# A change to a kernel

A Trainium2 kernel in raw Bass. Each change is traced through the code before it is run; then its result is given, and at the end why.

## The inputs

From the reference program:

~~~python
kernel_name = 'mk_macaron_d1_jaxref_r8_90b18b'
~~~

The reference program's inputs, by name, type and shape:

~~~text
L0_attn_x: float32 [4, 1024, 128]
L0_attn_w_qkv: float32 [384, 128]
L0_attn_w_proj: float32 [128, 128]
L0_attn_b_proj: float32 [128]
L0_attn_rel_bias_table: float32 [32, 16]
L0_ffn_ln1_w: float32 [128]
L0_ffn_ln1_b: float32 [128]
L0_ffn_w_qkv: float32 [128, 384]
L0_ffn_w_proj: float32 [128, 128]
L0_ffn_ln2_w: float32 [128]
L0_ffn_ln2_b: float32 [128]
L0_ffn_gate_w: float32 [128, 8]
L0_ffn_gate_b: float32 [8]
L0_ffn_w1: float32 [8, 128, 512]
L0_ffn_w2: float32 [8, 512, 128]
~~~

## The kernel

This version passes the check below. Parts that the changes do not touch are left out, as marked.

~~~python
from contextlib import ExitStack
import numpy as np
import concourse.bass as bass
from concourse import mybir
F32 = mybir.dt.float32
BF16 = mybir.dt.bfloat16
I32 = mybir.dt.int32
ALU = mybir.AluOpType
ACT = mybir.ActivationFunctionType
AX = mybir.AxisListType
P = 128
B, N, C, H = 4, 1024, 128, 16
D = C // H
TILES = B * N // P
GROUPS = TILES // 4
QUADS = H // 4
UNITS = B * QUADS
KT = N // P
HALF = 512
# ... lines 20 to 27 stand in the diff
MT = TILES + E - 1
# ... lines 29 to 40 stand in the diff
MAX_JOB = 10
class Core:
    def sem(self, name):
        self.used += 1
        return self.pool[self.used - 1]
    def clear(self, nc):
        first, count = self.pool[0].num, self.used
        assert [s.num for s in self.pool] == list(range(first, first + SEMAPHORES))
        with nc.Block() as block:
            @block.gpsimd
            def _(pool):
                pool.sem_clear(range(first, first + count))
        self.used = 0
def build(nc, x, out, w, consts):
    with ExitStack() as ctx:
        def sb(name, shape, dt=F32):
            return ctx.enter_context(nc.sbuf_tensor(name, shape, dt))
        def dram(name, shape, dt=F32):
            return nc.dram_tensor(name, shape, dt, kind="Internal").ap()
        k = Core()
        k.w, k.consts = w, consts
        k.pool = [ctx.enter_context(nc.semaphore(f"signal{i}")) for i in range(SEMAPHORES)]
        k.used = 0
        k.passed = ctx.enter_context(nc.semaphore("passed"))
        k.indirect = {n: [ctx.enter_context(nc.semaphore(f"{s}{n}")) for s in ("scattered", "gathered")]
# ... lines 66 to 68 left out
        k.heads = sb("heads_tokens", [P, TILES, C])
        k.zn = sb("normed_tokens", [P, TILES, C])
        k.ident = sb("ident", [P, P])
        k.minus_half = sb("minus_half", [P, 4])
# ... lines 73 to 80 stand in the diff
        k.max_dram = dram("neg_max", [16, 3, P], BF16)
        k.far_dram = dram("far_rows", [FAR_ROWS, H, N], BF16)
        k.strip_dram = dram("bias_by_rel", [H, RELS], BF16)
        k.near_dram = dram("bias_reversed", [3, H, RELS], BF16)
        k.strips = dram("bias_strips", [QUADS, P, 4, STRIP], BF16)
        k.nears = dram("bias_near", [QUADS, P, 4, 3, NEAR], BF16)
# ... lines 87 to 89 left out
        for n, mid in enumerate((False, True, False)):
            wt = w["mid"] if mid else w["ffn"]
            with ExitStack() as scope:
                k.sb = lambda name, shape, dt=F32, n=n, scope=scope: scope.enter_context(
                    nc.sbuf_tensor(f"{name}_{n}", shape, dt))
                phase_project(nc, k, n, wt, mid)
            with ExitStack() as scope:
                k.sb = lambda name, shape, dt=F32, n=n, scope=scope: scope.enter_context(
                    nc.sbuf_tensor(f"{name}_{n}", shape, dt))
                phase_attention(nc, k, n, mid)
            with ExitStack() as scope:
                k.sb = lambda name, shape, dt=F32, n=n, scope=scope: scope.enter_context(
                    nc.sbuf_tensor(f"{name}_{n}", shape, dt))
                if mid:
# ... lines 104 to 109 left out
def phase_init(nc, k, x):
    c = k.consts
    loaded, prep = k.sem("init_loaded"), k.sem("init_prep")
    zeroed, bias_mm, bias_sb = k.sem("init_zero"), k.sem("bias_mm"), k.sem("bias_sb")
    chain, stored, steps_in = k.sem("bias_chain"), k.sem("init_stored"), k.sem("steps_rows_in")
    by_rel, expanded = k.sem("bias_by_rel"), k.sem("bias_expanded")
    with (
        nc.sbuf_tensor("zeros", [P, 2048], F32) as zeros,
        nc.sbuf_tensor("onehot", [BUCKETS, 2, RELS], F32) as onehot,
        nc.sbuf_tensor("table", [BUCKETS, H], F32) as table,
        nc.sbuf_tensor("bias", [H, 2, RELS], F32) as bias,
        nc.sbuf_tensor("bias_rest", [H, RELS], F32) as rest,
        nc.sbuf_tensor("bias_parts", [H, 4, RELS], BF16) as parts,
        nc.sbuf_tensor("far_parts", [H, 3, P], BF16) as far,
        nc.sbuf_tensor("steps", [FAR_ROWS, N], F32) as steps,
        nc.sbuf_tensor("steps_b", [FAR_ROWS, N], BF16) as steps_b,
        nc.Block() as block,
    ):
        @block.sync
        def _(sp):
            sp.dma_start(onehot[:, :, :], c["onehot"]).then_inc(loaded, 16)
            sp.dma_start(table[:, :], c["table"]).then_inc(loaded, 16)
            sp.dma_start(steps[:, :], c["steps"]).then_inc(loaded, 16)
            sp.dma_start(k.ident[:, :], c["ident"]).then_inc(loaded, 16)
            sp.dma_start(k.x[:, :, :], x.rearrange("b (t p) c -> p (b t) c", p=P)).then_inc(loaded, 16)
            sp.wait_ge(prep, 1)
            for t in range(0, MT, 13):
                sp.dma_start(k.sorted.rearrange("(t p) c -> p t c", p=P)[:, t:t + 13, :],
                             zeros[:, 0:13 * C].rearrange("p (t c) -> p t c", c=C)).then_inc(stored, 16)
            sp.dma_start(k.far_dram.rearrange("r h n -> (r h) n")[0:P, :],
                         zeros[:, 0:N // 2].bitcast(BF16)).then_inc(zeroed, 16)
            sp.dma_start(k.far_dram.rearrange("r h n -> (r h) n")[P:2 * P, :],
                         zeros[:, 0:N // 2].bitcast(BF16)).then_inc(zeroed, 16)
            sp.dma_start(k.far_dram.rearrange("r h n -> (r h) n")[2 * P:FAR_ROWS * H, :],
                         zeros[0:FAR_ROWS * H - 2 * P, 0:N // 2].bitcast(BF16)).then_inc(zeroed, 16)
            sp.wait_ge(prep, 2)
            sp.dma_start(k.strip_dram, parts[:, 3, :]).then_inc(by_rel, 16)
            for s in range(3):
                sp.dma_start(k.near_dram[s], parts[:, s, :]).then_inc(by_rel, 16)
            sp.wait_ge(by_rel, 4 * 16)
            for q in range(QUADS):
                sp.dma_start(k.strips[q].rearrange("p j c -> j p c"), bass.AP(
                    k.strip_dram.tensor, q * 4 * RELS + P,
# ... lines 153 to 168 stand in the diff
            sp.wait_ge(expanded, QUADS * 4 * 16)
        @block.tensor
        def _(pe):
            pe.wait_ge(loaded, 5 * 16)
            for o in range(2):
                for n in range(RELS // 512):
                    bank = k.psum[(o * 4 + n) % 4]
                    if o * 4 + n >= 4:
                        pe.wait_ge(bias_sb, o * 4 + n - 3)
                    pe.matmul(bank[0:H, :], table[:, :], onehot[:, o, n * 512:(n + 1) * 512],
                              start=True, stop=True).then_inc(bias_mm, 1)
        @block.scalar
        def _(act):
            for o in range(2):
                for n in range(RELS // 512):
                    act.wait_ge(bias_mm, o * 4 + n + 1)
                    act.activation(bias[:, o, n * 512:(n + 1) * 512], k.psum[(o * 4 + n) % 4][0:H, :],
                                   ACT.Copy).then_inc(bias_sb, 1)
        @block.vector
        def _(dve):
            links = [0]
            def link(instruction):
                links[0] += 1
                instruction.then_inc(chain, 1)
                dve.wait_ge(chain, links[0])
            dve.memset(zeros[:, :], 0.0).then_inc(prep, 1)
# ... lines 195 to 200 stand in the diff
            link(dve.tensor_copy(rest[:, 0:1], bias[:, 0, 0:1]))
            link(dve.tensor_scalar(bias[:, :, :], bias[:, :, :], rest[:, 0:1], None, op0=ALU.subtract))
            link(dve.tensor_copy(parts[:, 3, :], bias[:, 0, :]))
            link(dve.tensor_copy(parts[:, 0, :], bias[:, 1, :]))
            link(dve.tensor_tensor(rest[:, :], bias[:, 1, :], parts[:, 0, :], op=ALU.subtract))
            link(dve.tensor_copy(parts[:, 1, :], rest[:, :]))
            link(dve.tensor_tensor(rest[:, :], rest[:, :], parts[:, 1, :], op=ALU.subtract))
            link(dve.tensor_copy(parts[:, 2, :], rest[:, :]))
            for s in range(3):
                last = dve.tensor_copy(far[:, s, :], parts[:, s, 1:2].to_broadcast([H, P]))
            last.then_inc(prep, 1)
    k.clear(nc)
def phase_project(nc, k, n, wt, mid):
    sem = lambda name: k.sem(f"{name}{n}")
    weights_in, stats, rstd_ready = sem("p_weights"), sem("p_stats"), sem("p_rstd")
    link_sem, normed, turned, turned_sb = sem("p_chain"), sem("p_normed"), sem("p_turned"), sem("p_turned_sb")
    projected, copied, high, rest_ready = sem("p_projected"), sem("p_copied"), sem("p_high"), sem("p_rest")
    middle, split, resid = sem("p_middle"), sem("p_split"), sem("p_resid")
    stored = [sem(f"p_stored{p}") for p in range(2)]
    pads, shifted = sem("p_pads"), sem("p_shifted")
    wq = k.sb("w_qkv", [P, 3, C])
# ... lines 222 to 227 left out
    yt = [k.sb(f"p_yt{p}", [P, 512]) for p in range(2)]
    qk = [k.sb(f"p_qk{p}", [P, 2, 512]) for p in range(2)]
    rest = [k.sb(f"p_rest{p}", [P, 2, 512]) for p in range(2)]
    part = [k.sb(f"p_part{p}", [P, 3, 2, 512], BF16) for p in range(2)]
    vp = [k.sb(f"p_v{p}", [P, 4, H, VW]) for p in range(2)]
    norms = 1 if mid else 2
    dmas = 2 * PARTS + 1
    links = 2 * norms - 1
    with nc.Block() as block:
        @block.sync
        def _(sp):
            sp.dma_start(wq[:, :, :], wt["qkv"]).then_inc(weights_in, 16)
            if mid:
# ... lines 241 to 243 left out
            with sp.Fori(0, GROUPS // 2) as i:
                for p in range(2):
                    g = i * 2 + p
                    half = bass.ds(p * 512, 512)
                    sp.wait_ge(split, g + 1)
                    sp.sem_inc(k.passed, 1)
                    for r in range(PARTS):
                        sp.dma_start(k.q_dram[bass.ds(i, 1), r * D:(r + 1) * D, :, half].rearrange(
                            "o d h n -> (o d h) n"), part[p][:, SPLIT_Q[r], 0, :]).then_inc(stored[p], 16)
                        sp.dma_start(k.k_dram[bass.ds(i, 1), r * D:(r + 1) * D, :, half].rearrange(
                            "o d h n -> (o d h) n"), part[p][:, SPLIT_K[r], 1, :]).then_inc(stored[p], 16)
                    sp.dma_start(k.v_dram[bass.ds(i, 1), p * 4:p * 4 + 4, :, :].rearrange(
                        "o t p v -> p (o t) v"), vp[p][:, :, :, :].rearrange("p t h v -> p t (h v)")
                    ).then_inc(stored[p], 16)
            for p in range(2):
                sp.wait_ge(stored[p], GROUPS // 2 * dmas * 16)
            sp.wait_ge(weights_in, 32)
        @block.gpsimd
# ... lines 262 to 267 stand in the diff
            pool.wait_ge(weights_in, 32)
            with pool.Fori(0, GROUPS // 2) as i:
                for p in range(2):
                    g = i * 2 + p
                    for s in range(norms):
                        pool.wait_ge(stats, g * norms + s + 1)
                        pool.sem_inc(k.passed, 1)
# ... lines 275 to 279 left out
                    if mid:
                        for t in range(4):
                            pool.tensor_tensor(k.z[:, bass.ds(g * 4 + t, 1), :].rearrange("p o c -> p (o c)"),
                                               k.x[:, bass.ds(g * 4 + t, 1), :].rearrange("p o c -> p (o c)"),
                                               b_proj[:, :], op=ALU.add).then_inc(resid, 1)
        @block.vector
        def _(dve):
            def norm(g, p, s, src, dst, first):
                for t in range(4):
                    last = dve.bn_stats(st[p][:, t, :], src(t))
                last.then_inc(link_sem, 1)
                dve.wait_ge(link_sem, g * links + (0 if first else 2) + 1)
                dve.sem_inc(k.passed, 1)
                for t in range(4):
                    last = dve.bn_aggr(mv[p][:, t, :], st[p][:, t, :])
                last.then_inc(stats, 1)
                dve.wait_ge(rstd_ready, g * norms + s + 1)
                dve.wait_ge(stats, g * norms + s + 1)
                for t in range(4):
                    last = dve.tensor_scalar(dst(t), src(t), mv[p][:, t, 0:1], rstd[p][:, t:t + 1],
                                             op0=ALU.subtract, op1=ALU.mult)
                return last
            with dve.Fori(0, GROUPS // 2) as i:
                for p in range(2):
                    g = i * 2 + p
                    x_tile = lambda t: k.x[:, bass.ds(g * 4 + t, 1), :].rearrange("p o c -> p (o c)")
                    z_tile = lambda t: k.z[:, bass.ds(g * 4 + t, 1), :].rearrange("p o c -> p (o c)")
                    yn_tile = lambda t: yn[p][:, t, :]
                    if mid:
                        norm(g, p, 0, x_tile, yn_tile, True).then_inc(normed, 1)
                    else:
                        norm(g, p, 0, x_tile, z_tile, True).then_inc(link_sem, 1)
                        dve.wait_ge(link_sem, g * links + 2)
                        dve.sem_inc(k.passed, 1)
                        norm(g, p, 1, z_tile, yn_tile, False).then_inc(normed, 1)
                    dve.wait_ge(high, g + 1)
                    dve.tensor_tensor(rest[p][:, :, :], qk[p][:, :, :], part[p][:, 0, :, :],
                                      op=ALU.subtract).then_inc(rest_ready, 1)
                    dve.wait_ge(middle, g + 1)
                    dve.tensor_tensor(part[p][:, 2, :, :], rest[p][:, :, :], part[p][:, 1, :, :],
                                      op=ALU.subtract).then_inc(split, 1)
        @block.tensor
        def _(pe):
            with pe.Fori(0, GROUPS // 2) as i:
# ... lines 324 to 330 stand in the diff
                        last = pe.transpose(bank_t[:, t * P:(t + 1) * P], yn[p][:, t, :], k.ident[:, :])
                    last.then_inc(turned, 1)
# ... lines 333 to 339 stand in the diff
                                         wq[:, 2, :], start=True, stop=True)
                    last.then_inc(projected, 1)
        @block.scalar
        def _(act):
            act.wait_ge(weights_in, 32)
            act.wait_ge(pads, 4)
            with act.Fori(0, GROUPS // 2) as i:
                for p in range(2):
                    g = i * 2 + p
                    act.wait_ge(turned, g + 1)
                    if mid:
                        act.activation(yt[p][:, :], k.psum[2 * p][:, :], ACT.Copy).then_inc(turned_sb, 1)
                    else:
# ... lines 353 to 360 stand in the diff
                    act.activation(vp[p][:, :, :, 0:D],
                                   k.psum[2 * p + 1][:, :].rearrange("p (t h d) -> p t h d", t=4, d=D),
                                   ACT.Copy)
                    act.wait_ge(rest_ready, g + 1)
                    act.activation(part[p][:, 1, :, :], rest[p][:, :, :], ACT.Copy).then_inc(middle, 1)
    k.clear(nc)
def unit_schedule():
    order, max_mm = [], 0
    for s in range(EXP_STEPS):
        half, at = divmod(s, EXP_STEPS // 2)
        if at == HEADS_JOB:
            order.append(("heads", half))
        if at == MAX_JOB:
# ... lines 374 to 390 stand in the diff
    heads_sb, heads_turned, recips, heads_out = sem("a_heads_sb"), sem("a_heads_turned"), sem("a_recips"), sem("a_heads_out")
# ... lines 392 to 398 stand in the diff
    recip = k.sb("recip", [P, 4, 4])
    ident_b = k.sb("ident_b", [P, P], BF16)
# ... lines 401 to 439 stand in the diff
        sp.wait_ge(max_parts, u * 2 + half + 1)
        sp.sem_inc(k.passed, 1)
# ... lines 442 to 454 stand in the diff
        base = u * 6 + half * 3
        pool.wait_ge(max_read, u * 2 + half + 1)
        if not (isinstance(u, int) and u * 2 + half == 0):
            pool.wait_ge(max_rows, (u * 2 + half) * 64)
            pool.sem_inc(k.passed, 1)
        pool.tensor_copy(neg_parts[:, 0, :], neg[:, :]).then_inc(pool_chain, 1)
        pool.wait_ge(pool_chain, base + 1)
        pool.tensor_tensor(neg_rest[:, :], neg[:, :], neg_parts[:, 0, :], op=ALU.subtract).then_inc(pool_chain, 1)
        pool.wait_ge(pool_chain, base + 2)
        pool.sem_inc(k.passed, 1)
        pool.tensor_copy(neg_parts[:, 1, :], neg_rest[:, :]).then_inc(pool_chain, 1)
# ... lines 466 to 510 stand in the diff
            dve.wait_ge(max_parts, u * 2 + half)
        dve.tensor_scalar(neg[:, :], misc[0:16, 0:P], -1.0, None, op0=ALU.mult).then_inc(max_read, 1)
# ... lines 513 to 535 stand in the diff
    def pe_pv(pe, u, p, half, kt):
        pe.wait_ge(exps, u * EXP_STEPS + (half * KT + kt) * 4 + 4)
        if kt == 0 and not (isinstance(u, int) and u * 2 + half == 0):
            pe.wait_ge(heads_sb, u * 2 + half)
        pe.wait_ge(id_b_ready, 1)
        for j in range(4):
            last = pe.matmul(heads_bank[32 * j:32 * j + VW, :], k.vst[p][:, kt, j * VW:(j + 1) * VW],
                             probs[:, (kt % 2) * 4 + j, :], start=kt == 0, stop=kt == KT - 1)
        last.then_inc(pv, 1)
    def pe_heads(pe, hh):
        pe.wait_ge(heads_sb, hh + 1)
        pe.wait_ge(max_read, min(hh + 2, 2 * UNITS) if isinstance(hh, int) else hh + 2)
        pe.wait_ge(id_b_ready, 1)
        for t in range(4):
            last = pe.transpose(misc[:, t * P:(t + 1) * P], heads_t[:, t * P:(t + 1) * P], k.ident[:, :])
        last.then_inc(heads_turned, 1)
    def dve_heads(dve, hh, tile0, quad):
        turned = misc[:, :].rearrange("p (t j d) -> p t j d", t=4, d=VW)
# ... lines 554 to 556 left out
        dve.tensor_tensor(k.heads[:, bass.ds(tile0, 4), bass.ds(quad * (4 * D), 4 * D)].rearrange(
            "p t (j d) -> p t j d", d=D), turned[:, :, :, 0:D],
            recip[:, :, :].unsqueeze(3).to_broadcast([P, 4, 4, D]), op=ALU.mult).then_inc(heads_out, 1)
    def act_exp(act, u, s):
        half, rest = divmod(s, EXP_STEPS // 2)
        kt, j = divmod(rest, 4)
# ... lines 563 to 569 stand in the diff
            act.wait_ge(heads_turned, hh)
        act.activation(heads_t[:, :], heads_bank[:, :], ACT.Copy).then_inc(heads_sb, 1)
    order = unit_schedule()
    def prev_place(u, half):
        pu, ph = (u, 0) if half else (u - 1, 1)
        return (pu // QUADS) * KT + ph * 4, pu % QUADS
    def pe_unit(pe, u, p, first, last):
        for kind, v in order:
            if kind == "exp":
                pe_exp(pe, u, p, v)
                half, kt = divmod(v // 4, KT)
                if v % 4 == 3 and kt > 0:
                    pe_pv(pe, u, p, half, kt - 1)
                if v % 32 == 1 and half == 1:
                    pe_pv(pe, u, p, 0, KT - 1)
                elif v % 32 == 1 and not first:
                    pe_pv(pe, u - 1, 1 - p, 1, KT - 1)
            elif kind == "max" and not last:
                pe_max(pe, u + 1, 1 - p, v)
            elif kind == "heads" and not (first and v == 0):
                pe_heads(pe, u * 2 + v - 1)
            elif kind == "turn_max":
                if v == 0:
                    pe_turn_max(pe, u, 1, p)
                elif not last:
# ... lines 595 to 602 stand in the diff
            elif kind == "turn_max":
                if v == 0:
                    dve_turn_max(dve, u, 1)
                elif not last:
                    dve_turn_max(dve, u + 1, 0)
    def act_unit(act, u, first):
        for s in range(EXP_STEPS):
            if s % 32 == 4 and not (first and s == 4):
                act_heads(act, u * 2 + s // 32 - 1)
            act_exp(act, u, s)
    def sp_unit(sp, u, p, last):
        if not last:
            if not (isinstance(u, int) and u == 0):
                sp.wait_ge(pv, u * (2 * KT))
                sp.sem_inc(k.passed, 1)
# ... lines 618 to 633 left out
    with nc.Block() as block:
        @block.sync
        def _(sp):
            load_unit(sp, 0, 0)
            carry_max(sp, 0, 0, 0)
            units(sp, lambda u, p, first, last: sp_unit(sp, u, p, last))
        @block.gpsimd
        def _(pool):
            pool_parts(pool, 0, 0)
            units(pool, lambda u, p, first, last: pool_unit(pool, u, last))
        @block.scalar
        def _(act):
            act.activation(ident_b[:, :], k.ident[:, :], ACT.Copy).then_inc(id_b_ready, 1)
            units(act, lambda u, p, first, last: act_unit(act, u, first))
# ... lines 648 to 656 stand in the diff
            pe.wait_ge(heads_out, UNITS * 2 - 1)
            pe_heads(pe, UNITS * 2 - 1)
        @block.vector
# ... lines 660 to 666 stand in the diff
    k.clear(nc)
def phase_output(nc, k, n, wt, moe):
    pair = lambda name: [k.sem(f"{name}{n}_{p}") for p in range(2)]
    weights_in = k.sem("o_weights")
# ... lines 671 to 691 left out
    def group(t, g):
        return t[:, bass.ds(g * 4, 4), :]
    with nc.Block() as block:
# ... lines 695 to 703 left out
        def _(pool):
            with pool.Fori(0, GROUPS // 2) as i:
                for p in range(2):
                    g = i * 2 + p
                    pool.wait_ge(turned[p], i)
                    pool.sem_inc(k.passed, 1)
                    pool.tensor_copy(hs[p][:, :, :], group(k.heads, g)).then_inc(heads_in[p], 1)
                    if moe:
                        pool.wait_ge(stats[p], i + 1)
                        pool.sem_inc(k.passed, 1)
# ... lines 714 to 719 left out
                        pool.sem_inc(k.passed, 1)
                        pool.tensor_copy(group(k.zn, g), zs[p][:, :, :]).then_inc(kept[p], 1)
        @block.tensor
        def _(pe):
            with pe.Fori(0, GROUPS // 2) as i:
                for p in range(2):
                    bank_t, bank_o = k.psum[p], k.psum[2 + p]
# ... lines 727 to 751 left out
        def _(act):
            act.wait_ge(weights_in, n_weights * 16)
            with act.Fori(0, GROUPS // 2) as i:
                for p in range(2):
                    act.wait_ge(turned[p], i + 1)
                    act.activation(ht[p][:, :], k.psum[p][:, :], ACT.Copy).then_inc(turned_sb[p], 1)
                    if moe:
                        act.wait_ge(turned_n[p], i + 1)
                        act.activation(zt[p][:, :], k.psum[p][:, :], ACT.Identity, bias=aff[:, 1:2],
                                       scale=aff[:, 0:1]).then_inc(normed_t[p], 1)
        @block.vector
        def _(dve):
            with dve.Fori(0, GROUPS // 2) as i:
                for p in range(2):
                    g = i * 2 + p
                    dve.wait_ge(projected[p], i + 1)
                    bank = k.psum[2 + p]
# ... lines 769 to 776 left out
                    dve.sem_inc(k.passed, 1)
# ... lines 778 to 781 left out
                    dve.sem_inc(k.passed, 1)
# ... lines 783 to 801 left out
def phase_route(nc, k, n, route):
    consts_in, chain = k.sem("r_consts"), k.sem("r_chain")
    chosen, counted = k.sem("r_chosen"), k.sem("r_counted")
    route.rows = k.sb("rows", [P, TILES], I32)
    route.expert = k.sb("tile_expert", [1, MT], I32)
    tri = k.sb("before", [P, P])
# ... lines 808 to 813 left out
    through = k.sb("through", [P, TILES, E])
# ... lines 815 to 820 left out
    with nc.Block() as block:
# ... lines 822 to 835 left out
        def _(dve):
            links = [0]
            def link(instruction):
                links[0] += 1
                instruction.then_inc(chain, 1)
                dve.wait_ge(chain, links[0])
# ... lines 842 to 848 left out
            link(dve.tensor_tensor(rank[:, :, :], rank[:, :, :], per_expert(down, TILES), op=ALU.mult))
            link(dve.reduce_max(best[:, :], rank[:, :, :], AX.X))
# ... lines 851 to 854 left out
            for e in range(E):
                link(dve.tensor_tensor_scan(through[:, :, e], zero[:, :], total[:, :, e], 0.0,
                                            op0=ALU.add, op1=ALU.add))
            link(dve.tensor_tensor(over[:, :, :], through[:, TILES - 1, :].unsqueeze(2).to_broadcast([P, E, TILES]),
                                   bounds[:, :].unsqueeze(1).to_broadcast([P, E, TILES]), op=ALU.is_gt))
            link(dve.reduce_sum(tiles[:, :], over[:, :, :], AX.X))
            link(dve.tensor_tensor_scan(ends[:, :], zero[:, 0:E], tiles[:, :], 0.0, op0=ALU.add, op1=ALU.add))
            link(dve.tensor_tensor(starts[:, :], ends[:, :], tiles[:, :], op=ALU.subtract))
            link(dve.tensor_scalar(starts[:, :], starts[:, :], float(P), None, op0=ALU.mult))
            link(dve.tensor_tensor(place[:, :, :], through[:, :, :], total, op=ALU.subtract))
            link(dve.tensor_tensor(place[:, :, :], place[:, :, :],
                                   before_bank[:, 0:TILES * E].rearrange("p (t e) -> p t e", e=E), op=ALU.add))
            link(dve.tensor_tensor(place[:, :, :], place[:, :, :], per_expert(starts, TILES), op=ALU.add))
            link(dve.tensor_tensor(place[:, :, :], place[:, :, :], hot[:, :, :], op=ALU.mult))
            link(dve.reduce_sum(best[:, :], place[:, :, :], AX.X))
            link(dve.tensor_copy(route.rows[:, :], best[:, :]))
            link(dve.tensor_tensor(later[:, :, :], numbers[:, :].unsqueeze(2).to_broadcast([P, MT, E]),
                                   per_expert(ends, MT), op=ALU.is_ge))
            link(dve.reduce_sum(expert[:, :], later[:, :, :], AX.X))
            link(dve.tensor_scalar(expert[:, :], expert[:, :], float(E - 1), None, op0=ALU.min))
            link(dve.tensor_copy(route.expert[:, :], expert[0:1, :]))
    k.clear(nc)
def phase_experts(nc, k, n, route):
    SLOTS = 3
    slots = lambda name: [k.sem(f"{name}{n}_{r}") for r in range(SLOTS)]
    weights_in, summed = k.sem("m_weights"), k.sem("m_summed")
    scattered, gathered = k.indirect[n]
    tile_in, turned, turned_sb, hidden, gelu, hidden_t, hidden_t_sb, down, out_sb, stored = (slots(s) for s in (
# ... lines 883 to 885 left out
    w2 = k.sb("w2", [P, E * 4, C])
    y = [k.sb(f"m_y{r}", [P, C]) for r in range(SLOTS)]
    yt = [k.sb(f"m_yt{r}", [P, C]) for r in range(SLOTS)]
    hid = [k.sb(f"m_hid{r}", [P, HID]) for r in range(SLOTS)]
# ... lines 890 to 896 stand in the diff
        @block.sync
        def _(sp):
            sp.dma_start(w1[:, :, :], k.w["ffn"]["w1"].rearrange("e p h -> p e h")).then_inc(weights_in, 16)
            sp.dma_start(w2[:, :, :], k.w["ffn"]["w2"].rearrange("e (q p) c -> p (e q) c", p=P)
                         ).then_inc(weights_in, 16)
            sp.wait_ge(scattered, TILES * 16)
            with sp.Fori(0, trips) as i:
                for r in range(SLOTS):
                    sp.wait_ge(turned[r], i)
                    sp.sem_inc(k.passed, 1)
                    sp.dma_start(y[r][:, :], k.sorted[bass.ds((i * SLOTS + r) * P, P), :]).then_inc(tile_in[r], 16)
            sp.wait_ge(weights_in, 32)
        @block.gpsimd
        def _(pool):
            for t in range(TILES):
                pool.indirect_dma_start(
                    out=k.sorted, out_offset=bass.IndirectOffsetOnAxis(ap=route.rows[:, t:t + 1], axis=0),
                    in_=k.zn[:, t, :], in_offset=None).then_inc(scattered, 16)
            pool.wait_ge(scattered, TILES * 16)
            for r in range(SLOTS):
                pool.wait_ge(stored[r], trips * 16)
            for t in range(TILES):
                pool.indirect_dma_start(
                    out=k.heads[:, t, :], out_offset=None, in_=k.moved,
                    in_offset=bass.IndirectOffsetOnAxis(ap=route.rows[:, t:t + 1], axis=0)
# ... lines 922 to 924 left out
        def _(pe):
            pe.wait_ge(weights_in, 32)
            with pe.Fori(0, trips) as i:
                experts = []
                for r in range(SLOTS):
                    experts.append(pe.value_load(route.expert[0:1, bass.ds(i * SLOTS + r, 1)],
                                                 min_val=0, max_val=E - 1))
                for r in range(SLOTS):
# ... lines 933 to 935 left out
                    pe.transpose(bank_h[r][:, 0:P], y[r][:, :], k.ident[:, :]).then_inc(turned[r], 1)
# ... lines 937 to 958 left out
        def _(act):
            with act.Fori(0, trips) as i:
                for r in range(SLOTS):
                    act.wait_ge(turned[r], i + 1)
                    act.activation(yt[r][:, :], bank_h[r][:, 0:P], ACT.Identity, bias=route.aff[:, 1:2],
                                   scale=route.aff[:, 0:1]).then_inc(turned_sb[r], 1)
# ... lines 965 to 967 left out
                for r in range(SLOTS):
                    act.wait_ge(down[r], i + 1)
                    act.wait_ge(stored[r], i * 16)
                    act.activation(osb[r][:, :], bank_h[r][:, 0:P], ACT.Copy).then_inc(out_sb[r], 1)
                    act.wait_ge(out_sb[r], i + 1)
                    act.dma_start(k.moved[bass.ds((i * SLOTS + r) * P, P), :], osb[r][:, :]
                                  ).then_inc(stored[r], 16)
            for r in range(SLOTS):
                act.wait_ge(stored[r], trips * 16)
        @block.vector
        def _(dve):
            with dve.Fori(0, trips) as i:
                for r in range(SLOTS):
                    dve.wait_ge(hidden_t[r], i + 1)
                    dve.tensor_copy(hid_t[r][:, :], bank_t[r][:, :]).then_inc(hidden_t_sb[r], 1)
            dve.wait_ge(gathered, TILES * 16)
            dve.tensor_tensor(k.z[:, :, :], k.z[:, :, :], k.heads[:, :, :], op=ALU.add).then_inc(summed, 1)
# ... lines 985 to 988 left out
def phase_store(nc, k, out):
    stored = k.sem("stored")
    with nc.Block() as block:
        @block.sync
        def _(sp):
            sp.dma_start(out.rearrange("b (t p) c -> p (b t) c", p=P), k.x[:, :, :]).then_inc(stored, 16)
            sp.wait_ge(stored, 16)
def bucket(rel):
    half, exact, far = BUCKETS // 2, BUCKETS // 4, 128
    dist = np.minimum(np.abs(rel), far)
    large = exact + sum((dist ** (half - exact) >= exact ** (half - exact) * (far // exact) ** i).astype(int)
                        for i in range(1, half - exact))
    return (rel > 0) * half + np.where(dist < exact, dist, large)
def kernel(**inputs):
    import concourse.bacc as bacc
    from concourse.bass_utils import run_bass_kernel_spmd
    a = {name.removeprefix("L0_"): np.asarray(v) for name, v in inputs.items()}
    by_dim = lambda m: m.reshape(C, H, D).transpose(0, 2, 1).reshape(C, C)
    def qkv(m):
        return np.ascontiguousarray(np.stack([by_dim(m[:, :C]), by_dim(m[:, C:2 * C]), m[:, 2 * C:]], 1))
    rel = np.arange(RELS) - N
# ... lines 1010 to 1016 stand in the diff
        "mid_b_proj": a["attn_b_proj"], "table": a["attn_rel_bias_table"],
        "ffn_qkv": qkv(a["ffn_w_qkv"]), "ffn_proj": a["ffn_w_proj"],
        "ln1": np.stack([a["ffn_ln1_w"], a["ffn_ln1_b"]], 1), "ln2": np.stack([a["ffn_ln2_w"], a["ffn_ln2_b"]], 1),
        "gate_w": a["ffn_gate_w"], "gate_b": a["ffn_gate_b"], "w1": a["ffn_w1"], "w2": a["ffn_w2"],
        "onehot": onehot, "steps": steps, "ident": np.eye(P, dtype=np.float32),
        "before": np.triu(np.ones((P, P), np.float32), 1),
        "down": np.arange(E, 0, -1).astype(np.float32),
        "bounds": (np.arange(TILES) * P).astype(np.float32),
        "numbers": np.arange(MT).astype(np.float32),
    }
    nc = bacc.Bacc("TRN2", target_bir_lowering=False, num_devices=1)
    ins = {name: nc.dram_tensor(f"in_{name}", v.shape, F32, kind="ExternalInput").ap() for name, v in arrays.items()}
    out = nc.dram_tensor("out", (B, N, C), F32, kind="ExternalOutput").ap()
    w = {
        "mid": {"qkv": ins["mid_qkv"], "proj": ins["mid_proj"], "b_proj": ins["mid_b_proj"]},
# ... lines 1032 to 1037 left out
~~~

## The check

Each version is built for the chip and then run in the instruction-level simulator with its race detector on. The run must end, and the outputs must be finite and agree with the reference within bounds. A version can fail by a data race, a semaphore race, a deadlock, NaN or inf, wrong values, a read of memory that it has not written, or a refusal by the build. The simulator fills memory that was never written with NaN and refuses most reads of bytes that still belong to an earlier tile.

## Change 1, to the kernel above

~~~diff
--- before.py
+++ after.py
@@ -20,8 +20,10 @@
 PARTS = 6
 SPLIT_ROWS = PARTS * D
 MAX_ROWS = 3
-STEPS = 6
+STEPS = KT - 1
 FAR_ROWS = 3 * STEPS
+FAR_AT = 96
+MAX_AT = FAR_AT + FAR_ROWS
 SCALE = float(D) ** -0.5
 EPS = 1e-5
 E, HID = 8, 4 * C
@@ -29,12 +31,13 @@
 BUCKETS = 32
 RELS = 2 * N
 STRIP = N + 7 * P
-NEAR = P + P + 96
+MARGIN = 96
+NEAR = MARGIN + P + MARGIN
 VW = 32
 SPLIT_Q = (0, 1, 2, 0, 1, 0)
 SPLIT_K = (0, 0, 0, 1, 1, 2)
 EXP_STEPS = 2 * KT * 4
-MAX_TILES = 4 * KT
+MAX_TILES = 2 * 4 * KT
 MAX_START = 8
 HEADS_JOB = 6
 SEMAPHORES = 64
@@ -73,8 +76,7 @@
         k.qst = [sb(f"q_staged{p}", [P, 4, N], BF16) for p in range(2)]
         k.kst = [sb(f"k_staged{p}", [P, 4, N], BF16) for p in range(2)]
         k.vst = [sb(f"v_staged{p}", [P, KT, 4 * VW]) for p in range(2)]
-        k.psum = [ctx.enter_context(nc.psum_tensor(f"bank{i}", [P, 512], F32)) for i in range(4)]
-        k.wide = [ctx.enter_context(nc.psum_tensor(f"wide{i}", [P, N], F32)) for i in range(2)]
+        k.psum = [ctx.enter_context(nc.psum_tensor(f"bank{i}", [P, 512], F32)) for i in range(8)]
         k.q_dram = dram("q_parts", [B, PARTS * D, H, N], BF16)
         k.k_dram = dram("k_parts", [B, PARTS * D, H, N], BF16)
         k.v_dram = dram("v_ones", [B, KT, P, H * VW])
@@ -153,16 +155,16 @@
                     [[RELS, 4], [-1, P], [1, STRIP]])).then_inc(expanded, 16)
                 for s in range(3):
                     sp.dma_start(k.nears[q, :, :, s, :].rearrange("p j c -> j p c"), bass.AP(
-                        k.near_dram.tensor, (s * H + q * 4) * RELS + N - P,
+                        k.near_dram.tensor, (s * H + q * 4) * RELS + N - MARGIN,
                         [[RELS, 4], [-1, P], [1, NEAR]])).then_inc(expanded, 16)
             sp.wait_ge(zeroed, 48)
             for e in range(STEPS):
                 dst = k.far_dram.rearrange("(s e) h n -> e h s n", e=STEPS)[e]
-                sp.dma_start(dst[:, :, e * P:(e + 1) * P], far[:, :, :]).then_inc(stored, 16)
+                first, end = max(e * P - MARGIN, 0), (e + 1) * P - MARGIN
+                sp.dma_start(dst[:, :, first:end], far[:, :, 0:end - first]).then_inc(stored, 16)
             for p in range(2):
                 for j in range(4):
-                    sp.dma_start(k.kst[p][SPLIT_ROWS + MAX_ROWS:SPLIT_ROWS + MAX_ROWS + FAR_ROWS, j, :],
-                                 steps_b[:, :]).then_inc(steps_in, 16)
+                    sp.dma_start(k.kst[p][FAR_AT:FAR_AT + FAR_ROWS, j, :], steps_b[:, :]).then_inc(steps_in, 16)
             sp.wait_ge(steps_in, 8 * 16)
             sp.wait_ge(loaded, 5 * 16)
             sp.wait_ge(stored, (3 + STEPS) * 16)
@@ -195,6 +197,7 @@
             link(dve.memset(k.minus_half[:, :], -0.5))
             for p in range(2):
                 link(dve.memset(k.kst[p][:, :, :], 1.0))
+                link(dve.memset(k.qst[p][:, :, :], 0.0))
             dve.wait_ge(loaded, 5 * 16)
             link(dve.tensor_copy(steps_b[:, :], steps[:, :]))
             dve.wait_ge(bias_sb, 8)
@@ -262,6 +265,8 @@
         def _(pool):
             for p in range(2):
                 pool.memset(vp[p][:, :, :, :], 0.0).then_inc(pads, 1)
+                if not mid:
+                    pool.memset(k.qst[p][FAR_AT:P, :, :], 0.0)
             pool.wait_ge(pads, 2)
             for p in range(2):
                 pool.memset(vp[p][:, :, :, D:D + 1], 1.0).then_inc(pads, 1)
@@ -324,7 +329,6 @@
                 for p in range(2):
                     g = i * 2 + p
                     bank_t, bank_v = k.psum[2 * p], k.psum[2 * p + 1]
-                    wide = k.wide[p]
                     pe.wait_ge(normed, g + 1)
                     pe.wait_ge(weights_in, 32)
                     for t in range(4):
@@ -333,7 +337,7 @@
                     pe.wait_ge(turned_sb, g + 1)
                     pe.wait_ge(weights_in, 32)
                     for s in range(2):
-                        pe.matmul(wide[:, s * 512:(s + 1) * 512], wq[:, s, :], yt[p][:, :],
+                        pe.matmul(k.psum[4 + 2 * p + s][:, :], wq[:, s, :], yt[p][:, :],
                                   start=True, stop=True)
                     for t in range(4):
                         last = pe.matmul(bank_v[:, t * P:(t + 1) * P], yt[p][:, t * P:(t + 1) * P],
@@ -353,8 +357,8 @@
                         act.activation(yt[p][:, :], k.psum[2 * p][:, :], ACT.Identity, bias=aff[:, 1:2],
                                        scale=aff[:, 0:1]).then_inc(turned_sb, 1)
                     act.wait_ge(projected, g + 1)
-                    act.activation(qk[p][:, 0, :], k.wide[p][:, 0:512], ACT.Copy, scale=SCALE)
-                    act.activation(qk[p][:, 1, :], k.wide[p][:, 512:1024], ACT.Copy).then_inc(copied, 1)
+                    act.activation(qk[p][:, 0, :], k.psum[4 + 2 * p][:, :], ACT.Copy, scale=SCALE)
+                    act.activation(qk[p][:, 1, :], k.psum[5 + 2 * p][:, :], ACT.Copy).then_inc(copied, 1)
                     act.wait_ge(stored[p], i * (dmas * 16))
                     act.wait_ge(copied, g + 1)
                     act.activation(part[p][:, 0, :, :], qk[p][:, :, :], ACT.Copy).then_inc(high, 1)
@@ -374,17 +378,16 @@
             order.append(("turn_max", half))
         order.append(("exp", s))
         if s >= MAX_START:
-            due = (s + 1 - MAX_START) * 2 * MAX_TILES // (EXP_STEPS - MAX_START)
+            due = (s + 1 - MAX_START) * MAX_TILES // (EXP_STEPS - MAX_START)
             while max_mm < due:
                 order.append(("max", max_mm))
                 max_mm += 1
     return order
 def phase_attention(nc, k, n, mid):
     sem = lambda name: k.sem(f"{name}{n}")
-    rows_per_head = P if mid else P // 2
-    contract = SPLIT_ROWS + MAX_ROWS + (FAR_ROWS if mid else 0)
     staged, v_in = sem("a_staged"), sem("a_v_in")
     scores, maxed, turned_max = sem("a_scores"), sem("a_maxed"), sem("a_turned_max")
+    row_maxed = sem("a_row_maxed")
     max_read, max_parts, max_out, max_rows = sem("a_max_read"), sem("a_max_parts"), sem("a_max_out"), sem("a_max_rows")
     pool_chain = sem("a_pool_chain")
     scores_t, exps, pv, heads_done = sem("a_scores_t"), sem("a_exps"), sem("a_pv"), sem("a_heads_done")
@@ -392,7 +395,8 @@
     id_b_ready = sem("a_idb")
     probs = k.sb("probs", [P, 8, HALF])
     heads_t = k.sb("heads_t", [P, HALF])
-    maxes = [k.sb(f"maxes{p}", [P, 2, 16]) for p in range(2)]
+    maxes = [k.sb(f"maxes{p}", [P, 2, 16, 2]) for p in range(2)]
+    row_max = k.sb("row_max", [P, 16])
     neg = k.sb("neg_max", [16, P])
     neg_rest = k.sb("neg_rest", [16, P])
     neg_parts = k.sb("neg_parts", [16, 3, P], BF16)
@@ -401,39 +405,24 @@
     if mid:
         strips = [k.sb(f"strips{p}", [P, 4, STRIP], BF16) for p in range(2)]
         near = [k.sb(f"near{p}", [P, 4, 3, NEAR], BF16) for p in range(2)]
-        biased = k.sb("biased", [P, 2, N], BF16)
-    exp_bank = k.psum[0:2]
-    heads_bank, misc = k.psum[2], k.psum[3]
-    q_loads = (4 + 4 + 1 + 1 + 1) if mid else 4
-    LOADS = q_loads * 16
+        biased = k.sb("biased", [P, 2, HALF], BF16)
+    exp_bank, max_bank = k.psum[0:3], k.psum[3:6]
+    heads_bank, misc = k.psum[6], k.psum[7]
+    LOADS = (5 if mid else 2) * 16
     v_loads = 16
-    def head_rows(j, rows):
-        base = 0 if mid else (j % 2) * rows_per_head
-        slot = j if mid else j // 2
-        return slice(base, base + rows), slot
     def load_unit(sp, u, p):
         b, quad = u // QUADS, u % QUADS
         one = lambda v: bass.ds(v, 1)
+        heads = bass.ds(quad * 4, 4)
+        for dst, src in ((k.qst, k.q_dram), (k.kst, k.k_dram)):
+            sp.dma_start(dst[p][0:SPLIT_ROWS, :, :], src[one(b), :, heads, :].rearrange("o r h n -> (o r) h n")
+                         ).then_inc(staged, 16)
         if mid:
-            for j in range(4):
-                h = quad * 4 + j
-                for dst, src in ((k.qst, k.q_dram), (k.kst, k.k_dram)):
-                    sp.dma_start(dst[p][0:SPLIT_ROWS, j, :],
-                                 src[one(b), :, one(h), :].rearrange("o r e n -> (o r) (e n)")
-                                 ).then_inc(staged, 16)
-            first = SPLIT_ROWS + MAX_ROWS
-            sp.dma_start(k.qst[p][first:first + FAR_ROWS, :, :],
-                         k.far_dram[:, bass.ds(quad * 4, 4), :]).then_inc(staged, 16)
+            sp.dma_start(k.qst[p][FAR_AT:FAR_AT + FAR_ROWS, :, :], k.far_dram[:, heads, :]).then_inc(staged, 16)
             sp.dma_start(strips[p][:, :, :], k.strips[one(quad), :, :, :].rearrange("o p j c -> (o p) j c")
                          ).then_inc(staged, 16)
             sp.dma_start(near[p][:, :, :, :], k.nears[one(quad), :, :, :, :].rearrange("o p j s c -> (o p) j s c")
                          ).then_inc(staged, 16)
-        else:
-            for side in range(2):
-                for dst, src in ((k.qst, k.q_dram), (k.kst, k.k_dram)):
-                    sp.dma_start(dst[p][side * 64:side * 64 + SPLIT_ROWS, 0:2, :],
-                                 src[one(b), :, bass.ds(quad * 4 + side, 2, 2), :].rearrange(
-                                     "o r s n -> (o r) s n")).then_inc(staged, 16)
         sp.dma_start(k.vst[p][:, :, :], k.v_dram[one(b), :, :, bass.ds(quad * (4 * VW), 4 * VW)].rearrange(
             "o t p v -> p (o t) v")).then_inc(v_in, 16)
     def carry_max(sp, u, half, p):
@@ -442,13 +431,9 @@
         sp.dma_start(k.max_dram, neg_parts[:, :, :]).then_inc(max_out, 16)
         sp.wait_ge(max_out, u * 32 + half * 16 + 16)
         src = k.max_dram.rearrange("(j t) s c -> s j t c", t=4)
-        for side in range(1 if mid else 2):
-            dst = k.qst[p][side * 64 + SPLIT_ROWS:side * 64 + SPLIT_ROWS + MAX_ROWS,
-                           0:(4 if mid else 2), half * HALF:(half + 1) * HALF]
-            for s in range(4 if mid else 2):
-                head = s if mid else 2 * s + side
-                sp.dma_start(dst[:, s, :].rearrange("r (t c) -> r t c", t=4), src[:, head, :, :]
-                             ).then_inc(max_rows, 16)
+        for j in range(4):
+            sp.dma_start(k.qst[p][MAX_AT:MAX_AT + MAX_ROWS, j, half * HALF:(half + 1) * HALF].rearrange(
+                "r (t c) -> r t c", t=4), src[:, j, :, :]).then_inc(max_rows, 16)
         sp.wait_ge(max_rows, (u * 2 + half + 1) * 64)
         sp.sem_inc(k.passed, 1)
     def pool_parts(pool, u, half):
@@ -466,45 +451,51 @@
         pool.wait_ge(pool_chain, base + 3)
         pool.tensor_tensor(neg_parts[:, 2, :], neg_rest[:, :], neg_parts[:, 1, :],
                            op=ALU.subtract).then_inc(max_parts, 1)
-    def pe_max(pe, u, p, mm):
-        tile, chunk = divmod(mm, 2)
-        half, rest = divmod(tile, 16)
-        j, qt = divmod(rest, 4)
-        if chunk == 0:
-            if not (isinstance(u, int) and u * MAX_TILES + tile < 2):
-                pe.wait_ge(maxed, u * MAX_TILES + tile - 1)
-            if tile == 0:
-                pe.wait_ge(staged, u * LOADS + LOADS)
-            pe.wait_ge(id_b_ready, 1)
-        rows, slot = head_rows(j, SPLIT_ROWS)
-        q0 = half * HALF + qt * P
-        mm_ = pe.matmul(k.wide[tile % 2][:, chunk * 512:(chunk + 1) * 512], k.qst[p][rows, slot, q0:q0 + P],
-                        k.kst[p][rows, slot, chunk * 512:(chunk + 1) * 512], start=True, stop=True)
-        if chunk:
-            mm_.then_inc(scores, 1)
+    def last_user(n):
+        return n - 3 if n >= 3 else (-1, -3, -2)[n]
+    def max_place(tile):
+        half, rest = divmod(tile, MAX_TILES // 2)
+        row, chunk = divmod(rest, 2)
+        j, qt = divmod(row, 4)
+        return half, row, j, half * 4 + qt, slice(chunk * HALF, (chunk + 1) * HALF), chunk
+    def pe_max(pe, u, p, tile):
+        half, row, j, qtile, keys, chunk = max_place(tile)
+        if not (isinstance(u, int) and u * MAX_TILES + tile < 3):
+            pe.wait_ge(maxed, u * MAX_TILES + last_user(tile) + 1)
+        if tile == 0:
+            pe.wait_ge(staged, u * LOADS + LOADS)
+        pe.matmul(max_bank[tile % 3][:, :], k.qst[p][0:FAR_AT, j, qtile * P:(qtile + 1) * P],
+                  k.kst[p][0:FAR_AT, j, keys], start=True, stop=True).then_inc(scores, 1)
     def dve_max(dve, u, p, tile):
-        half, rest = divmod(tile, 16)
-        j, qt = divmod(rest, 4)
-        qtile = half * 4 + qt
-        dve.wait_ge(scores, u * MAX_TILES + tile + 1)
-        dve.sem_inc(k.passed, 1)
-        dst = maxes[p][:, half, rest:rest + 1]
+        half, row, j, qtile, keys, chunk = max_place(tile)
+        bank = max_bank[tile % 3]
+        dst = maxes[p][:, half, row, chunk:chunk + 1]
         if mid:
             if not (isinstance(u, int) and u * MAX_TILES + tile < 2):
                 dve.wait_ge(maxed, u * MAX_TILES + tile - 1)
                 dve.sem_inc(k.passed, 1)
-            dve.tensor_tensor_reduce(out=biased[:, tile % 2, :], in0=k.wide[tile % 2][:, :],
-                                     in1=strips[p][:, j, (7 - qtile) * P:(7 - qtile) * P + N],
+            dve.wait_ge(scores, u * MAX_TILES + tile + 1)
+            dve.sem_inc(k.passed, 1)
+            first = (KT - 1 - qtile) * P + chunk * HALF
+            dve.tensor_tensor_reduce(out=biased[:, tile % 2, :], in0=bank[:, :],
+                                     in1=strips[p][:, j, first:first + HALF],
                                      scale=1.0, scalar=-3.0e38, op0=ALU.add, op1=ALU.max,
                                      accum_out=dst).then_inc(maxed, 1)
         else:
-            dve.reduce_max(dst, k.wide[tile % 2][:, :], AX.X).then_inc(maxed, 1)
+            dve.wait_ge(scores, u * MAX_TILES + tile + 1)
+            dve.reduce_max(dst, bank[:, :], AX.X).then_inc(maxed, 1)
+        if row == 15 and chunk:
+            if not (isinstance(u, int) and u * 2 + half == 0):
+                dve.wait_ge(turned_max, u * 2 + half)
+            dve.wait_ge(maxed, u * MAX_TILES + tile + 1)
+            dve.tensor_tensor(row_max[:, :], maxes[p][:, half, :, 0], maxes[p][:, half, :, 1],
+                              op=ALU.max).then_inc(row_maxed, 1)
     def pe_turn_max(pe, u, half, p):
-        pe.wait_ge(maxed, u * MAX_TILES + half * 16 + 16)
+        pe.wait_ge(row_maxed, u * 2 + half + 1)
         if not (isinstance(u, int) and u == 0):
             pe.wait_ge(heads_out, u * 2 + half - 1)
         pe.wait_ge(id_b_ready, 1)
-        pe.transpose(misc[0:16, 0:P], maxes[p][:, half, :], k.ident[:, :]).then_inc(turned_max, 1)
+        pe.transpose(misc[0:16, 0:P], row_max[:, :], k.ident[:, :]).then_inc(turned_max, 1)
     def dve_turn_max(dve, u, half):
         dve.wait_ge(turned_max, u * 2 + half + 1)
         if not (isinstance(u, int) and u * 2 + half == 0):
@@ -513,23 +504,22 @@
     def pe_exp(pe, u, p, s):
         half, rest = divmod(s, EXP_STEPS // 2)
         kt, j = divmod(rest, 4)
-        if not (isinstance(u, int) and u == 0 and s < 2):
-            pe.wait_ge(exps, u * EXP_STEPS + s - 1)
+        if not (isinstance(u, int) and u == 0 and s < 3):
+            pe.wait_ge(exps, u * EXP_STEPS + last_user(s) + 1)
         if rest == 0:
             pe.wait_ge(max_rows, (u * 2 + half + 1) * 64)
         if s == 0:
             pe.wait_ge(v_in, u * v_loads + v_loads)
         pe.wait_ge(id_b_ready, 1)
-        rows, slot = head_rows(j, contract)
-        bank = exp_bank[s % 2]
-        lo, hi = max(kt * P - P, half * HALF), min(kt * P + P + 96, (half + 1) * HALF)
+        bank = exp_bank[s % 3]
+        lo, hi = max(kt * P - MARGIN, half * HALF), min(kt * P + P + MARGIN, (half + 1) * HALF)
         biased_cols = mid and hi > lo
-        mm_ = pe.matmul(bank[:, :], k.kst[p][rows, slot, kt * P:(kt + 1) * P],
-                        k.qst[p][rows, slot, half * HALF:(half + 1) * HALF],
+        mm_ = pe.matmul(bank[:, :], k.kst[p][:, j, kt * P:(kt + 1) * P],
+                        k.qst[p][:, j, half * HALF:(half + 1) * HALF],
                         start=True, stop=not biased_cols)
         if biased_cols:
             for part in range(3):
-                c0 = lo - (kt * P - P)
+                c0 = lo - (kt * P - MARGIN)
                 mm_ = pe.matmul(bank[:, lo - half * HALF:hi - half * HALF], ident_b[:, :],
                                 near[p][:, j, part, c0:c0 + hi - lo], start=False, stop=part == 2)
         mm_.then_inc(scores_t, 1)
@@ -563,7 +553,7 @@
         act.wait_ge(scores_t, u * EXP_STEPS + s + 1)
         if j == 0 and not (isinstance(u, int) and u * 16 + half * KT + kt < 2):
             act.wait_ge(pv, u * 16 + half * KT + kt - 1)
-        act.activation(probs[:, (kt % 2) * 4 + j, :], exp_bank[s % 2][:, :], ACT.Exp).then_inc(exps, 1)
+        act.activation(probs[:, (kt % 2) * 4 + j, :], exp_bank[s % 3][:, :], ACT.Exp).then_inc(exps, 1)
     def act_heads(act, hh):
         act.wait_ge(pv, hh * KT + KT)
         if not (isinstance(hh, int) and hh == 0):
@@ -595,8 +585,8 @@
                     pe_turn_max(pe, u + 1, 0, 1 - p)
     def dve_unit(dve, u, p, first, last):
         for kind, v in order:
-            if kind == "max" and v % 2 and not last:
-                dve_max(dve, u + 1, 1 - p, v // 2)
+            if kind == "max" and not last:
+                dve_max(dve, u + 1, 1 - p, v)
             elif kind == "heads" and not (first and v == 0):
                 tile0, quad = prev_place(u, v)
                 dve_heads(dve, u * 2 + v - 1, tile0, quad)
@@ -648,9 +638,9 @@
             act_heads(act, UNITS * 2 - 1)
         @block.tensor
         def _(pe):
-            for mm in range(2 * MAX_TILES):
-                pe_max(pe, 0, 0, mm)
-                if mm == MAX_TILES + 1:
+            for t in range(MAX_TILES):
+                pe_max(pe, 0, 0, t)
+                if t == MAX_TILES // 2 + 2:
                     pe_turn_max(pe, 0, 0, 0)
             units(pe, lambda u, p, first, last: pe_unit(pe, u, p, first, last))
             pe_pv(pe, UNITS - 1, 1, 1, KT - 1)
@@ -660,7 +650,7 @@
         def _(dve):
             for t in range(MAX_TILES):
                 dve_max(dve, 0, 0, t)
-                if t == MAX_TILES // 2:
+                if t == MAX_TILES // 2 + 2:
                     dve_turn_max(dve, 0, 0)
             units(dve, lambda u, p, first, last: dve_unit(dve, u, p, first, last))
             dve_heads(dve, UNITS * 2 - 1, TILES - 4, QUADS - 1)
@@ -890,7 +880,7 @@
     hid_t = [k.sb(f"m_hid_t{r}", [P, HID]) for r in range(SLOTS)]
     osb = [k.sb(f"m_out{r}", [P, C]) for r in range(SLOTS)]
     bank_h = k.psum[0:3]
-    bank_t = [k.psum[3], k.wide[0][:, 0:512], k.wide[0][:, 512:1024]]
+    bank_t = k.psum[3:6]
     trips = MT // SLOTS
     assert trips * SLOTS == MT
     with nc.Block() as block:
@@ -1010,7 +1000,7 @@
     onehot = np.zeros((BUCKETS, 2, RELS), np.float32)
     onehot[bucket(rel), 0, np.arange(RELS)] = 1
     onehot[bucket(-rel), 1, np.arange(RELS)] = 1
-    steps = np.tile((np.arange(N)[None, :] >= P * (np.arange(STEPS)[:, None] + 2)).astype(np.float32), (3, 1))
+    steps = np.tile((np.arange(N)[None, :] >= P * (np.arange(STEPS)[:, None] + 1)).astype(np.float32), (3, 1))
     arrays = {
         "x": a["attn_x"],
         "mid_qkv": qkv(a["attn_w_qkv"].T), "mid_proj": np.ascontiguousarray(a["attn_w_proj"].T),
~~~

### Trace

1. Hunks in order.
- Constants: `STEPS` 6→7, `FAR_ROWS`=21, `FAR_AT`=96, `MAX_AT`=117, `MARGIN`=96, `NEAR`=320, `MAX_TILES`=64.
- PSUM: eight single banks replace four banks and two `wide` tensors.
- `phase_init`: near offset `N - MARGIN`; far rows written at `first:end`; steps go to `kst[96:117]`; new DVE memset of `qst` to 0.
- `phase_project`: new `pool.memset(k.qst[p][FAR_AT:P])` when not `mid`; q and k matmuls use banks `4+2p+s`.
- `phase_attention`: new `row_maxed`, `row_max`; `maxes` gains a chunk axis; `exp_bank` 0..2, `max_bank` 3..5, `heads_bank` 6, `misc` 7; `LOADS` 80 or 32; one layout for loads; max rows at 117..119; `last_user`; `pe_exp` contracts all 128 rows; prologue positions move.
- Experts: `bank_t` = banks 3..5. Host: `steps` thresholds become `P*(e+1)`.

2. `phase_init` far rows. `far_dram` has 21×16=336 rows; the third zero DMA covers rows 256..335 from `zeros[0:80]`, in range. `zeroed` still reaches 48. For e=0 the columns are 0:32, for e=1 32:160, for e=6 672:800: disjoint, width at most 128. `stored` gets 3 DMAs (MT=39, step 13) plus 7, equal to `(3 + STEPS) * 16`. The steps DMA into `kst[96:117]` follows `wait_ge(prep, 2)`, whose second increment comes after every linked DVE instruction, the `kst` memsets included.

3. Bias geometry. Query column q in step e satisfies q < (e+1)·128−96, and row e of `steps` is 1 for keys ≥ (e+1)·128. So key tile kt gets the far term exactly when q < kt·128−96, where `lo` begins. The nearest such pair differs by 97. By `bucket`, the top bucket starts where dist^8 ≥ 8^8·16^7, dist ≈ 90.5, so 97 is saturated. On the upper side q ≥ kt·128+224 against key ≤ kt·128+127 also gives 97. The near source index N−96−p+c with c = q−(kt·128−96) equals N + q − key. The largest index is 928+319=1247 < 2048. The geometry agrees.

4. Full-row contraction. Rows 0..47 hold data; rows 48..95 have `qst`=0 from init against `kst`=1; rows 96..116 pair far rows with steps; 117..119 pair the max parts with ones; 120..127 are 0×1. For n=0 and n=2, rows 96..116 of `qst` must be zero, which the new Pool memset supplies after the mid phase. All rows are written before a read. `pe_max` reads rows 0:96 only, so it stays clear of `carry_max` writes at 117..119.

5. The new Pool memset and its neighbours. Order on Pool: `memset(vp[0]).then_inc(pads)`, `memset(qst[0][96:128])` with no increment, `memset(vp[1]).then_inc(pads)`, `memset(qst[1][96:128])` with no increment, `wait_ge(pads, 2)`, two memsets of `vp`. Start partition 96 with 32 partitions in SBUF is a legal quadrant. Does anything in the same block touch `qst`? The printed lines of `phase_project` store to `q_dram` from `part`; none names `k.qst`.
The previous writers are in earlier blocks, among them the init DVE memset, whose completion `link` waits for, and the attention DMAs, waited through `staged` and `max_rows`.
The next accesses are in `phase_attention`: the `carry_max` DMA writing rows 117..119, and the `pe_exp` read. The memsets carry no semaphore. The Trainium skill, GPSIMD Engine Reference, says each Q7 core works through instructions in order on its own partitions, and an instruction completes only when all eight cores are done with writes landed. The later `pads` increments to 3 and 4 therefore follow cores 6 and 7 finishing both `qst` memsets. ACT holds `wait_ge(pads, 4)`, then `middle`→`split`→SP's stores, so SP reaches the next phase downstream of it. Whether the race detector credits this order for an instruction without its own increment is not shown by printed lines; the block ends and `k.clear` lie between as well.

6. Project banks. p=0 uses 0,1,4,5; p=1 uses 2,3,6,7. Group g+2 writes bank 4+2p after `wait_ge(turned_sb, g+3)`, an ACT increment queued behind the reads of group g; ScalarE's queue is strict FIFO per the Trainium skill, PSUM page, and `wait_ge(copied, g + 1)` covers completion of those copies.

7. `last_user` on `exp_bank`. 64 mod 3 = 1, and banks restart each unit. Step 0 uses bank 0, last used by step 63: wait u·64+0 ✓. Step 1, bank 1, last step 61: −3+1 gives u·64−2 = 62 done in the prior unit ✓. Step 2, bank 2, step 62: u·64−1 ✓. Step 40 waits for count 38, step 37, same bank 1. The same arithmetic holds for `maxed`, one increment per tile. Waits are skipped for u=0, indices below 3, so none is negative.

8. `row_max`. Tile 31 gives row 15, chunk 1. DVE waits `maxed` ≥ u·64+32, then writes `row_max`; index h=2u+half waits `turned_max` ≥ h, the transpose that read the former value. `maxes[p]` is rewritten two units later; by then DVE has waited `turned_max`, downstream of `row_maxed`.

9. Deadlock search. In unit u, tile due = (s−7)·64//56: tile 31 issues at s=35, tile 63 at s=63. `turn_max` sits at s=10 (index 2u+1) and s=42 (index 2u+2). At s=10 PE needs `row_maxed` ≥ 2u+2, made at s=63 of the previous unit ✓. At s=42 it needs 2u+3, made at s=35, which needs `turned_max` ≥ 2u+2, given at s=10 ✓. At s=63 DVE needs 2u+3, given at s=42 ✓. Prologue: PE turns after tile 34, needing `row_maxed` 1 from DVE tile 31, which needs `scores` 32, already issued. DVE's `dve_turn_max` after tile 34 needs only that turn. Tile 63 waits `turned_max` ≥ 1 ✓. No cycle appears.

10. Removed `sem_inc(k.passed)` in the non-mid `dve_max`. It was an increment, not a wait. The path now has `wait scores`, `reduce_max`; at row 15 two waits precede one `tensor_tensor`, a pattern also in `norm`. No printed line reads `passed`. `biased[:, tile%2]` keeps its `maxed` wait.

11. Loads and semaphores. Mid: 2+1+1+1 = 5 DMAs = 80; otherwise 32 ✓, and waits use full totals. `max_rows` gets 4×16=64 per half. Unit u+1's loads follow `wait_ge(pv, u*16)`; lines 618 to 633 are left out. One extra semaphore against 64; the printed attention names number about twenty. SBUF shrinks in `near` and `biased`. `strips` slice ends at 896+512+512=1920=`STRIP`. Experts use banks 0..2 and 3..5, disjoint.

12. Weighing. Counts, geometry, bank rotation and wait chains all close. No certain fault was found. The riskiest new access is `pool.memset(k.qst[p][FAR_AT:P, :, :], 0.0)`, unsignalled, and closed by the later `pads` increments with `act.wait_ge(pads, 4)` and the block ends; a reported data race there remains possible. The forecast is a pass.

Verdict before the run: it passes the check (chance of passing: 66 in 100).

### Result

The version failed with a data race.

~~~text
RaceCondition: Serialization hazard (Pool instruction with Q7 core 6 writing SBUF partitions 96-111 then Pool instruction with Q7 core 0 writing SBUF partitions 96-111): the earlier instruction is Pool instruction #5 and engine Pool is only synchronized with Pool instructions through #4 when the current instruction issues; two Q7 cores both reading, or both writing, the same 16 SBUF partitions at the same time can corrupt data and hang the Pool engine (seen on trn2 hardware). Make the Pool engine wait for the earlier instruction's completion before it issues the current one.
Earlier instruction:
I-315 :  PL Memset out=[dt.float32@p_v0_0_set:[[2048, 128], [1, 2048]]] mode=Const constant=0  update:S[signal16]++1
Current instruction:
I-316 :  PL Memset out=[dt.bfloat16@q_staged0_set+393216:[[4096, 32], [1, 4096]]] mode=Const constant=0 
~~~

## Trying a fix

The earlier instruction, Pool #5 (I-315), is `pool.memset(vp[p][:, :, :, :], 0.0)` with p=0 on 128 partitions: its core 6 writes partitions 96-111. The current one, I-316, is the added `pool.memset(k.qst[p][FAR_AT:P, :, :], 0.0)`: offset 393216 = 96·4096, 32 partitions. Cores count from that start, so its core 0 writes 96-111. Pool is synchronized only through #4; no wait stands between them. Step 5 assumed cores 6 and 7. The same clash follows before the p=1 `vp` memset, and again at `qst[1]`. A repair needs either waits around each partition-96 memset or one common core mapping. Clearing all of `qst[p]` from partition 0 supplies the mapping for every pair; rows 0:48 are reloaded and 48:96 must be zero anyway. Counting the memsets in `pads` also signals their completion.

~~~diff
--- before.py
+++ after.py
@@ -267,6 +267,6 @@
                 pool.memset(vp[p][:, :, :, :], 0.0).then_inc(pads, 1)
                 if not mid:
-                    pool.memset(k.qst[p][FAR_AT:P, :, :], 0.0)
-            pool.wait_ge(pads, 2)
+                    pool.memset(k.qst[p][:, :, :], 0.0).then_inc(pads, 1)
+            pool.wait_ge(pads, 2 if mid else 4)
             for p in range(2):
                 pool.memset(vp[p][:, :, :, D:D + 1], 1.0).then_inc(pads, 1)
@@ -347,5 +347,5 @@
         def _(act):
             act.wait_ge(weights_in, 32)
-            act.wait_ge(pads, 4)
+            act.wait_ge(pads, 4 if mid else 6)
             with act.Fori(0, GROUPS // 2) as i:
                 for p in range(2):
~~~

All four clearing memsets now start at partition 0, so each core keeps its own 16 partitions. Without `mid`, `pads` reaches 4 before the ones are written and 6 afterwards; with `mid` it stays 2 and 4, matching both waits. No memory or semaphore is added. Rows 0:96 are now cleared as well, between attention phases, and reloaded where needed. The main risk is a second fault in the large attention change that this early stop hid. Chance of passing: 77 in 100.

The patched version passed the check.

The run confirms that the patched version, not run on a chip, passes; no second fault appeared. The common start cures the clash. It gives up clearing only rows 96 to 127, and makes the ones memsets wait for the `qst` clears. No run tested the added `pads` counts alone. "A repair needs either waits" or "one common core mapping" is too narrow: clearing on another engine would also remove the pair.

## Why change 1 failed

The deciding rule is the message's own: two Q7 cores must not both read or both write the same 16 SBUF partitions at once, even when the tensors differ. The Trainium skill, GPSIMD Engine Reference, adds that consecutive Pool instructions are no barrier between cores.

Before the change, the two `vp` memsets also stood back to back without a wait. Both start at partition 0, so each core kept its own partitions. The message reports corruption and hangs on trn2 hardware.

The trace in hindsight. Step 5 went wrong. It listed the right neighbours, then asked only "Does anything in the same block touch `qst`?" and followed accesses to those bytes. It took "in order on its own partitions" to hold across operands with different starts, and skipped the cited page's warning that consecutive Pool instructions are no barrier. It also named cores 6 and 7 for the `qst` memsets, which run on cores 0 and 1, because the cores are counted from the operand's start partition. The printed code showed the risk: `k.qst[p][FAR_AT:P, :, :]` was the one printed Pool operand with a nonzero start partition, and it followed a 128-partition memset without a wait. Step 12 picked the right line but closed it with `act.wait_ge(pads, 4)`, which orders only later accesses, not the Pool memsets against each other.

To carry over. When a change adds a Pool instruction whose operand starts at a different partition than its Pool neighbours, check for a completion wait between them even if the tensors differ, because the shared partitions may then belong to different Q7 cores.
